# A change to a kernel

A Trainium2 kernel in raw Bass. Each change is traced through the code before it is run; then its result is given, and at the end why.

## The inputs

From the reference program:

~~~python
kernel_name = 'mk_adaln_d1_jaxref_r8_610ca8'
~~~

The reference program's inputs, by name, type and shape:

~~~text
L0_attn_hidden_states: float32 [1, 1024, 512]
L0_attn_scales_q: float32 [4, 4096]
L0_attn_scales_k: float32 [4, 1024]
L0_attn_scales_v: float32 [4, 1024]
L0_attn_scales_o: float32 [32, 512]
L0_attn_qw_q: int32 [512, 4096]
L0_attn_qw_k: int32 [512, 1024]
L0_attn_qw_v: int32 [512, 1024]
L0_attn_qw_o: int32 [4096, 512]
L0_ffn_W_gate: float16 [1792, 512]
L0_ffn_W_up: float16 [1792, 512]
L0_ffn_W_down: float16 [512, 1792]
L0_c: float32 [1, 512]
L0_wmod: float32 [512, 3072]
~~~

## The kernel

This version passes the check below. Parts that the changes do not touch are left out, as marked.

~~~python
from contextlib import ExitStack
from concourse import mybir
ALU = mybir.AluOpType
ACT = mybir.ActivationFunctionType
AX = mybir.AxisListType
F32 = mybir.dt.float32
F32R = mybir.dt.float32r
BF16 = mybir.dt.bfloat16
F16 = mybir.dt.float16
I32 = mybir.dt.int32
P = 128
S, H = 1024, 512
NH, NKV, HD = 32, 8, 128
HPG = NH // NKV
M = 1792
KT = H // P
ST = S // P
QB = 512
NB = S // QB
TPB = QB // P
UNITS = NB * HPG
TILES = UNITS * TPB
JOBS = 2 + 2 * HPG
JWK, JWV, JWQ, JWO = 0, 1, 2, 2 + HPG
SCALE = float(HD) ** -0.5
EPS = 1e-5
ZERO = 8.0
MT = M // P
NSMALL = 256
def f32(ap):
    return ap.bitcast(F32)
class Allocator:
    def __init__(self, nc, ctx):
        self.nc, self.ctx = nc, ctx
    def sbuf(self, name, shape, dt=F32):
        return self.ctx.enter_context(self.nc.sbuf_tensor(name, shape, dt))
    def sbuf_shared(self, name, shape, shared_shape=None):
        with self.nc.sbuf_tensor(name + "_place", shared_shape or shape, F32) as place:
            pass
        return self.sbuf(name, shape, F32R), place
    def psum(self, name, shape, dt=F32):
        return self.ctx.enter_context(self.nc.psum_tensor(name, shape, dt))
    def sem(self, name):
        return self.ctx.enter_context(self.nc.semaphore(name))
class Normalise:
    def __init__(self, al, tag, x, xn, z, shift, scale1, ident, hT_hi, hT_lo):
        self.x, self.xn, self.z, self.shift, self.scale1 = x, xn, z, shift, scale1
        self.ident, self.hT_hi, self.hT_lo = ident, hT_hi, hT_lo
        (self.stats_done, self.aggr_done, self.var_done, self.std_done, self.rstd_done, self.xn_done, self.turned,
         self.modulated, self.hi_done, self.lo_done) = (
            al.sem(tag + n) for n in ("stats_done", "aggr_done", "var_done", "std_done", "rstd_done", "xn_done",
                                      "turned", "modulated", "hi_done", "lo_done"))
    def use(self, banks, columns=None):
        self.banks = banks
        if columns is not None:
            self.stats, self.mv, self.var, self.std, self.rstd, self.fix = columns
    def tokens_dve(self, dve, b):
# ... lines 58 to 78 left out
        for i in tiles:
            dve.tensor_scalar(self.xn[:, i, :], x[:, i, :], mv[:, i, 0:1], rstd[:, i:i + 1],
                              ALU.subtract, ALU.mult).then_inc(self.xn_done, 1)
    def root_act(self, act, b):
        half = slice(b * TPB, (b + 1) * TPB)
        act.wait_ge(self.var_done, b + 1)
        act.activation(self.std[:, half], self.var[:, half], ACT.Sqrt).then_inc(self.std_done, 1)
    def piece_pe(self, pe, n):
        b, kt = n // KT, n % KT
        if kt == 0:
            pe.wait_ge(self.xn_done, (b + 1) * TPB)
        banks = len(self.banks)
        if n >= banks:
            pe.wait_ge(self.modulated, n - banks + 1)
        for t in range(TPB):
            mm = pe.transpose(self.banks[n % banks][:, t * P:(t + 1) * P],
                              self.xn[:, b * TPB + t, kt * P:(kt + 1) * P], self.ident[:, :])
        mm.then_inc(self.turned, 1)
    def piece_act(self, act, n):
        b, kt = n // KT, n % KT
        act.wait_ge(self.turned, n + 1)
        if n >= 2:
            act.wait_ge(self.lo_done, n - 1)
        act.activation(self.z[:, n % 2, :], self.banks[n % len(self.banks)], ACT.Identity,
                       bias=self.shift[:, kt:kt + 1], scale=self.scale1[:, kt:kt + 1]).then_inc(self.modulated, 1)
        act.wait_ge(self.modulated, n + 1)
        act.copy(self.hT_hi[:, kt, b * QB:(b + 1) * QB], self.z[:, n % 2, :]).then_inc(self.hi_done, 1)
    def piece_lo(self, eng, n):
        b, kt = n // KT, n % KT
        c = slice(b * QB, (b + 1) * QB)
        eng.wait_ge(self.hi_done, n + 1)
        eng.tensor_tensor(self.hT_lo[:, kt, c], self.z[:, n % 2, :], f32(self.hT_hi[:, kt, c]),
                          ALU.subtract).then_inc(self.lo_done, 1)
def chunks_of(n):
    b, t = n // (HPG * TPB), n % TPB
    first = n if b == 0 else HPG * TPB + 2 * (n - HPG * TPB)
    width = b * TPB + t + 1
    return [(first + k, TPB * k, min(TPB, width - TPB * k)) for k in range(b + 1)]
CHUNKS = HPG * TPB * 3
def attention_phase(nc, hT_hi, hT_lo, acc, ident, masks, kT_hi, kT_lo, pT_hi, pT_lo, x, z2, norm2, gates, mod_cols, raw,
                    raw_loaded, ffn_dram, x_dram, wmod_dram, c_dram,
                    wjobs, sjobs, cos_dram, sin_dram, ident_dram, masks_dram, r_scratch):
    identb, maskb = masks[:, 0, :], masks[:, 1, :]
    ctx = ExitStack()
    with ctx:
        al = Allocator(nc, ctx)
        sbuf, psum, sem = al.sbuf, al.psum, al.sem
        cosT, sinT = sbuf("cosT", [P, S]), sbuf("sinT", [P, S])
        v_hi, v_lo = sbuf("v_hi", [P, ST, HD], F32R), sbuf("v_lo", [P, ST, HD], F32R)
        kv_parts = [al.sbuf_shared(n, [P, KT, HD], [P, H]) for n in ("wk_hi", "wk_lo", "wv_hi", "wv_lo")]
        q_parts = [[al.sbuf_shared(f"wq_{n}{h}", [P, KT, HD], [P, H]) for n in ("hi", "lo")] for h in range(HPG)]
        (wk_hi, wk_lo, wv_hi, wv_lo), kv_places = [x[0] for x in kv_parts], [x[1] for x in kv_parts]
        wq_hi, wq_lo = [x[0][0] for x in q_parts], [x[1][0] for x in q_parts]
# ... lines 132 to 144 left out
        r_spread = z2
# ... lines 146 to 148 left out
        row_recip = sbuf("row_recip", [P, 2, TPB])
        ps = psum("ps", [P, 8, 512])
        SCORES = [ps[:, 0:2, :].rearrange("p a n -> p (a n)"), ps[:, 2:4, :].rearrange("p a n -> p (a n)")]
        TURN, CTX, PROJ = [ps[:, 4, :], ps[:, 5, :]], ps[:, 6, :], ps[:, 7, :]
# ... lines 153 to 159 left out
        norm = Normalise(al, "n1_", x, xn, z, mod1[:, 0:KT], mod1[:, KT:2 * KT], ident, hT_hi, hT_lo)
        norm.use(TURN, columns)
        norm2.use(TURN, columns)
        MOD2 = [(2, kv_places, roped_k[:, 0, :]),
                (5, kv_places, roped_k[:, 1, :]),
                (3, q_places[0], w_scale[:, 0, :]),
                (4, q_places[1], w_scale[:, 1, :])]
        MOD2_LOAD, MOD2_SUM = (0, 3, 4, 5), (2, 4, 6, 7)
        c_loaded, consts_loaded, wmod_loaded = sem("c_loaded"), sem("consts_loaded"), sem("wmod_loaded")
        x_loaded = [sem(f"x_loaded{b}") for b in range(NB)]
        silu_done, ones_ready = sem("silu_done"), sem("ones_ready")
        mod1_sums, mod1_ready, mod1_copied = sem("mod1_sums"), sem("mod1_ready"), sem("mod1_copied")
        mod2_loaded, mod2_sums, mod2_ready, mod2_steps = (
            sem(n) for n in ("mod2_loaded", "mod2_sums", "mod2_ready", "mod2_steps"))
        x_again = [sem(f"x_again{b}") for b in range(NB)]
        gate_ready, gate_copied = sem("gate_ready"), sem("gate_copied")
        residual_scaled = [sem("residual_scaled_pool"), sem("residual_scaled_dve")]
        residual_added = [sem(f"residual_added{b}") for b in range(NB)]
        tables_loaded = sem("tables_loaded")
        w_loaded = [sem("w_loaded0"), sem("w_loaded1")]
        w_dequant, w_hi_done, w_lo_done = sem("w_dequant"), sem("w_hi_done"), sem("w_lo_done")
        k_proj, k_swapped, k_cos, k_sin, k_roped, k_hi_done, k_lo_done = (
            sem(n) for n in ("k_proj", "k_swapped", "k_cos", "k_sin", "k_roped", "k_hi_done", "k_lo_done"))
        v_proj, v_copied, v_turned, v_hi_done, v_lo_done = (
            sem(n) for n in ("v_proj", "v_copied", "v_turned", "v_hi_done", "v_lo_done"))
        q_proj, q_swapped, q_cos, q_sin, q_roped, q_hi_done, q_lo_done = (
            sem(n) for n in ("q_proj", "q_swapped", "q_cos", "q_sin", "q_roped", "q_hi_done", "q_lo_done"))
        scores_ready, min_ready, probs_ready = sem("scores_ready"), sem("min_ready"), sem("probs_ready")
        turn_ready, turn_hi, turn_lo = sem("turn_ready"), sem("turn_hi"), sem("turn_lo")
        recip_ready, r_stored, r_loaded = sem("recip_ready"), sem("r_stored"), sem("r_loaded")
        ctx_ready, ctx_scaled, ctx_hi_done, ctx_lo_done = (
            sem(n) for n in ("ctx_ready", "ctx_scaled", "ctx_hi_done", "ctx_lo_done"))
        out_ready, out_added = sem("out_ready"), sem("out_added")
        block = ctx.enter_context(nc.Block())
        PV_AT = (0, 2)
        OUT_AT = HPG + 1
        OUT_SLOTS = ((0, 1), (0, 2), (1, 0), (1, 1))
        def over_groups(body):
            for g in range(NKV):
                body(g, g == 0, g == NKV - 1)
        JOBS_IN = ([], [], [JWO], [JWO + 1, JWO + 2], [JWO + 3, JWQ], [JWK, JWQ + 1], [JWV, JWQ + 2], [JWQ + 3])
        AHEAD = JWO
        def jobs_in(g, u, last):
            before = sum(len(x) for x in JOBS_IN[:u])
            jobs = []
            for i, k in enumerate(JOBS_IN[u]):
                if k >= JWO:
                    jobs.append((g, k, AHEAD + g * JOBS + before + i, (before + i) % 2))
                elif not last:
                    jobs.append((g + 1, k, AHEAD + g * JOBS + before + i, (before + i) % 2))
            return jobs
        def all_jobs(g, last):
            return [j for u in range(UNITS) for j in jobs_in(g, u, last)]
        def out_tile(g, u, t, first):
            if u == 0:
                return None if first else (1, t, g * ST - TPB + t, CTX)
            if (u - OUT_AT, t) in OUT_SLOTS:
                i = OUT_SLOTS.index((u - OUT_AT, t))
                return 0, i, g * ST + i, PROJ
            return None
        def q_quarters(u, t, last):
            if last and u + 2 >= UNITS:
                return []
            if u == OUT_AT:
                return {3: [0, 1, 2, 3]}.get(t, [])
            if u == OUT_AT + 1:
                return {2: [0, 1], 3: [2, 3]}.get(t, [])
            return {1: [0, 1], 2: [2], 3: [3]}.get(t, [])
        def ctx_split_slot(u):
            return (u + 2, 2) if u == HPG else (u + 2, 0)
        def w_parts(k):
            if k == JWK:
                hi, lo = wk_hi, wk_lo
            elif k == JWV:
                hi, lo = wv_hi, wv_lo
            elif k < JWO:
                hi, lo = wq_hi[k - JWQ], wq_lo[k - JWQ]
            else:
                return wo_hi[k - JWO][:, :], wo_lo[k - JWO][:, :]
            return hi[:, :, :].rearrange("p t n -> p (t n)"), lo[:, :, :].rearrange("p t n -> p (t n)")
        def turned_parts(n, j0, nj):
            b, t = n // (HPG * TPB), n % TPB
            at = j0 + TPB * (1 - b)
            return pT_hi[:, at:at + nj, t * P:(t + 1) * P], pT_lo[:, at:at + nj, t * P:(t + 1) * P]
        def chunk(bank, nj):
            return TURN[bank][:, 0:nj * P].rearrange("p (j q) -> p j q", q=P)
        KEYS, VALUES = [ps[:, 0, :], ps[:, 1, :]], [ps[:, 2, :], ps[:, 3, :]]
        GATE_ROWS = [PROJ, TURN[1]]
        VTURN = ps[:, 4:6, :].rearrange("p a n -> p (a n)")
        def gate_tile(eng, i, scaled):
            eng.tensor_tensor(acc[:, i, :], acc[:, i, :], gates[:, 0, :], ALU.mult).then_inc(scaled, 1)
        def add_x(eng, i, scaled, count, done):
            eng.wait_ge(scaled, count)
            eng.tensor_tensor(acc[:, i, :], acc[:, i, :], x[:, i, :], ALU.add).then_inc(done, 1)
        @block.sync
        def _(sp):
            def load_job(g, k, slot):
                sp.dma_start(w_int[:, slot, :], wjobs[g, k]).then_inc(w_loaded[slot], 16)
                sp.dma_start(w_scale[:, slot, :], sjobs[g, k].partition_broadcast(P)).then_inc(w_loaded[slot], 16)
            def spread_recip(g, u):
                sp.wait_ge(recip_ready, g * UNITS + u + 1)
                sp.dma_start(r_scratch[u % 2].rearrange("(t p) -> p t", p=P), row_recip[:, u % 2, :],
                             allow_slow_non_contiguous=True).then_inc(r_stored, 16)
                sp.wait_ge(r_stored, (g * UNITS + u + 1) * 16)
                sp.dma_start(r_spread[:, u % 2, :], r_scratch[u % 2].partition_broadcast(P)).then_inc(r_loaded, 16)
            def load_x(b, loaded):
                sp.dma_start(x[:, b * TPB:(b + 1) * TPB, :],
                             x_dram[b * QB:(b + 1) * QB, :].rearrange("(t p) n -> p t n", p=P)).then_inc(loaded[b], 16)
            def load_mod2(j):
                col, places, _ = MOD2[j]
                for kt in range(KT):
                    sp.dma_start(places[kt][:, :], wmod_dram[kt * P:(kt + 1) * P, col * H:(col + 1) * H])\
                        .then_inc(mod2_loaded, 16)
            sp.dma_start(c_col[:, :], c_dram).then_inc(c_loaded, 16)
            load_x(0, x_loaded)
            for j, w in enumerate((w_shift, w_scale1)):
                sp.dma_start(w[:, :, :], wmod_dram[:, j * H:(j + 1) * H].rearrange("(t p) n -> p t n", p=P))\
                    .then_inc(wmod_loaded, 16)
            sp.dma_start(ident[:, :], ident_dram).then_inc(consts_loaded, 16)
            sp.dma_start(masks[:, :, :], masks_dram).then_inc(consts_loaded, 16)
            load_job(0, 0, 0)
            load_x(1, x_loaded)
            for k in range(1, AHEAD):
                if k >= 2:
                    sp.wait_ge(w_dequant, k - 1)
                load_job(0, k, k % 2)
                if k == 1:
                    sp.dma_start(cosT[:, :], cos_dram).then_inc(tables_loaded, 16)
                    sp.dma_start(sinT[:, :], sin_dram).then_inc(tables_loaded, 16)
            for g, k, number, slot in all_jobs(0, False)[:2]:
                sp.wait_ge(w_dequant, number - 1)
                load_job(g, k, slot)
            def body(g, first, last):
                jobs = [(x[0], x[1]) for x in all_jobs(g, last)[2:]]
                if not last:
                    jobs += [(g + 1, JWO), (g + 1, JWO + 1)]
                for u in range(UNITS):
                    for _, _, number, slot in jobs_in(g, u, last):
                        if jobs:
                            sp.wait_ge(w_dequant, number + 1)
                            load_job(*jobs.pop(0), slot)
                    spread_recip(g, u)
                    if last and u in MOD2_LOAD:
                        j = MOD2_LOAD.index(u)
                        if j == 0:
                            sp.wait_ge(v_proj, NKV * NB)
                        elif j == 1:
                            sp.wait_ge(mod2_sums, KT)
                        else:
                            sp.wait_ge(q_proj, g * UNITS + HPG + 2 * (j - 1))
                        load_mod2(j)
                if last:
                    sp.wait_ge(ctx_ready, NKV * UNITS)
                    for b in range(NB):
                        load_x(b, x_again)
                    for s in range(2):
                        sp.dma_start(raw[:, s, :], ffn_dram[s]).then_inc(raw_loaded[s], 16)
            for g in range(NKV):
                body(g, g == 0, g == NKV - 1)
        @block.gpsimd
        def _(pool):
            pool.memset(ones[:, :], 1.0).then_inc(ones_ready, 1)
            def w_lo(number, k, slot):
                hi, lo = w_parts(k)
                pool.wait_ge(w_hi_done, number + 1)
                pool.tensor_tensor(lo, w_full[:, slot, :], f32(hi), ALU.subtract).then_inc(w_lo_done, 1)
            def q_add(unit):
                pool.wait_ge(q_sin, unit + 1)
                pool.tensor_tensor(roped[:, :], cosed, sined, ALU.add).then_inc(q_roped, 1)
            def ctx_lo_part(g, u):
                pool.wait_ge(ctx_hi_done, g * UNITS + u + 1)
                pool.tensor_tensor(ctx_lo[:, u % HPG, :], ctx_full[:, :], f32(ctx_hi[:, u % HPG, :]),
                                   ALU.subtract).then_inc(ctx_lo_done, 1)
            w_lo(0, 0, 0)
            for n in range(KT):
# ... lines 335 to 373 left out
        def _(act):
            def w_hi(number, k, slot):
                act.wait_ge(w_dequant, number + 1)
                act.copy(w_parts(k)[0], w_full[:, slot, :]).then_inc(w_hi_done, 1)
            def swap_halves(src):
                act.copy(swapped[0:64, :], src[64:128, :])
                return act.copy(swapped[64:128, :], src[0:64, :])
            def q_swap(unit, src):
                act.wait_ge(q_proj, unit + 1)
                swap_halves(src).then_inc(q_swapped, 1)
            def q_hi(unit, u):
                act.wait_ge(q_roped, unit + 1)
                act.copy(qT_hi[:, u % 2, :], roped[:, :]).then_inc(q_hi_done, 1)
            def turn(g, n):
                for c, j0, nj in chunks_of(n):
                    act.wait_ge(turn_ready, g * CHUNKS + c + 1)
                    act.copy(turned_parts(n, j0, nj)[0], chunk(c % 2, nj)).then_inc(turn_hi, 1)
            def ctx_hi_part(g, u):
                act.wait_ge(ctx_scaled, g * UNITS + u + 1)
                if u == HPG:
                    act.wait_ge(out_ready, g * ST + TPB)
                act.copy(ctx_hi[:, u % HPG, :], ctx_full[:, :]).then_inc(ctx_hi_done, 1)
            def k_swap(g, half):
                act.wait_ge(k_proj, g * NB + half + 1)
                if half:
                    act.wait_ge(k_sin, g * NB + half)
                swap_halves(KEYS[half]).then_inc(k_swapped, 1)
            def k_hi(g, half):
                act.wait_ge(k_roped, g * NB + half + 1)
                act.copy(kT_hi[:, half * QB:(half + 1) * QB], roped_k[:, half, :]).then_inc(k_hi_done, 1)
            def v_copy(g, half):
                act.wait_ge(v_proj, g * NB + half + 1)
                act.copy(vT[:, half * QB:(half + 1) * QB], VALUES[half]).then_inc(v_copied, 1)
            def v_hi_part(g):
                act.wait_ge(v_turned, g + 1)
                act.copy(v_hi[:, :, :].rearrange("p t d -> p (t d)"), VTURN).then_inc(v_hi_done, 1)
            act.wait_ge(c_loaded, 16)
            act.activation(c_silu[:, :], c_col[:, :], ACT.Silu).then_inc(silu_done, 1)
# ... lines 412 to 436 left out
            def body(g, first, last):
                for n in range(TILES):
                    u, t = n // TPB, n % TPB
                    width = (u // HPG * TPB + t + 1) * P
                    more = not (last and u == UNITS - 1)
                    if t == 0 and more:
                        q_swap(g * UNITS + u + 1, PROJ)
                    if n >= 2:
                        turn(g, n - 2)
                    act.wait_ge(min_ready, g * TILES + n + 1)
                    act.activation(probs[:, n % 2, 0:width], SCORES[n % 2][:, 0:width], ACT.Exp,
                                   bias=neg_max[:, n % 2:n % 2 + 1], scale=-1.0,
                                   accum_out=row_sum[:, u % 2, t:t + 1]).then_inc(probs_ready, 1)
                    if t == 1 and more:
                        q_hi(g * UNITS + u + 1, u + 1)
                    for w in range(UNITS):
                        if ctx_split_slot(w) == (u, t):
                            ctx_hi_part(g, w)
                    jobs = jobs_in(g, u, last)
                    if 2 <= t < 2 + len(jobs):
                        _, k, number, slot = jobs[t - 2]
                        w_hi(number, k, slot)
                ctx_hi_part(g, UNITS - 2)
                if not last:
                    k_swap(g + 1, 0)
                    k_swap(g + 1, 1)
                turn(g, TILES - 2)
                if not last:
                    k_hi(g + 1, 0)
                    v_copy(g + 1, 0)
                turn(g, TILES - 1)
                if not last:
                    k_hi(g + 1, 1)
                    v_copy(g + 1, 1)
                ctx_hi_part(g, UNITS - 1)
                if not last:
                    v_hi_part(g + 1)
                else:
                    for j in range(2):
                        act.wait_ge(gate_ready, j + 1)
                        act.copy(gates[:, j, :], GATE_ROWS[j]).then_inc(gate_copied, 1)
                    norm2.root_act(act, 0)
                    for n in range(KT):
# ... lines 480 to 483 left out
        def _(dve):
            def dequant(g, k, number, slot, count):
                dve.wait_ge(w_loaded[slot], count * 32)
                if not (isinstance(number, int) and number < 2):
                    dve.wait_ge(w_lo_done, number - 1)
                dve.scalar_tensor_tensor(out=w_full[:, slot, :], in0=w_int[:, slot, :], scalar=-ZERO,
                                         in1=w_scale[:, slot, :], op0=ALU.add, op1=ALU.mult).then_inc(w_dequant, 1)
            def q_rope(unit, u, src, first=False):
                c = slice(u // HPG * QB, (u // HPG + 1) * QB)
                dve.wait_ge(q_swapped, unit + 1)
                if not first:
                    dve.wait_ge(q_roped, unit)
                dve.scalar_tensor_tensor(out=cosed, in0=src, scalar=-SCALE, in1=cosT[:, c],
                                         op0=ALU.mult, op1=ALU.mult).then_inc(q_cos, 1)
                dve.scalar_tensor_tensor(out=sined, in0=swapped[:, :], scalar=-SCALE, in1=sinT[:, c],
                                         op0=ALU.mult, op1=ALU.mult).then_inc(q_sin, 1)
            def q_lo_part(unit, u):
                dve.wait_ge(q_hi_done, unit + 1)
                dve.tensor_tensor(qT_lo[:, u % 2, :], roped[:, :], f32(qT_hi[:, u % 2, :]),
                                  ALU.subtract).then_inc(q_lo_done, 1)
            def k_rope(g, half):
                c = slice(half * QB, (half + 1) * QB)
                i = g * NB + half + 1
                dve.wait_ge(k_swapped, i)
                dve.tensor_tensor(roped_k[:, half, :], KEYS[half], cosT[:, c], ALU.mult).then_inc(k_cos, 1)
                if not isinstance(g, int) or g:
                    dve.wait_ge(q_roped, g * UNITS + 1)
                dve.tensor_tensor(sined, swapped[:, :], sinT[:, c], ALU.mult).then_inc(k_sin, 1)
                dve.wait_ge(k_cos, i)
                dve.wait_ge(k_sin, i)
                dve.tensor_tensor(roped_k[:, half, :], roped_k[:, half, :], sined, ALU.add).then_inc(k_roped, 1)
                dve.wait_ge(k_roped, i)
            def k_lo_part(g, half):
                c = slice(half * QB, (half + 1) * QB)
                dve.wait_ge(k_hi_done, g * NB + half + 1)
                dve.tensor_tensor(kT_lo[:, c], roped_k[:, half, :], f32(kT_hi[:, c]),
                                  ALU.subtract).then_inc(k_lo_done, 1)
            def v_lo_part(g):
                dve.wait_ge(v_hi_done, g + 1)
                dve.tensor_tensor(v_lo[:, :, :].rearrange("p t d -> p (t d)"), VTURN,
                                  f32(v_hi[:, :, :].rearrange("p t d -> p (t d)")), ALU.subtract).then_inc(v_lo_done, 1)
            def turn(g, n):
                for c, j0, nj in chunks_of(n):
                    hi, lo = turned_parts(n, j0, nj)
                    dve.wait_ge(turn_hi, g * CHUNKS + c + 1)
                    dve.tensor_tensor(lo, chunk(c % 2, nj), f32(hi), ALU.subtract).then_inc(turn_lo, 1)
            def recip(g, u):
                dve.wait_ge(probs_ready, g * TILES + (u + 1) * TPB)
                dve.reciprocal(row_recip[:, u % 2, :], row_sum[:, u % 2, :]).then_inc(recip_ready, 1)
            def ctx_scale(g, u):
                dve.wait_ge(ctx_ready, g * UNITS + u + 1)
                dve.wait_ge(r_loaded, (g * UNITS + u + 1) * 16)
                dve.wait_ge(ctx_lo_done, g * UNITS + u + 1)
                dve.tensor_tensor(ctx_full[:, :], CTX, r_spread[:, u % 2, :], ALU.mult).then_inc(ctx_scaled, 1)
            def out_add(number, tile, src):
                dve.wait_ge(out_ready, number + 1)
                dve.tensor_tensor(acc[:, tile, :], src, acc[:, tile, :], ALU.add).then_inc(out_added, 1)
            def weigh(rows, kt, total, sums, count):
                if kt == 0:
                    dve.tensor_scalar(total, rows, c_silu[:, kt:kt + 1], None, ALU.mult).then_inc(sums, 1)
                else:
                    dve.wait_ge(sums, count)
                    dve.scalar_tensor_tensor(out=total, in0=rows, scalar=c_silu[:, kt:kt + 1], in1=total,
                                             op0=ALU.mult, op1=ALU.add).then_inc(sums, 1)
            def mod2_sum(j, kt):
                _, places, total = MOD2[j]
                dve.wait_ge(mod2_loaded, 16 * (j + 1) * KT)
                weigh(places[kt][:, :], kt, total, mod2_sums, j * KT + kt)
            def mod2_columns():
                gates, rest = slice(0, 2 * KT), slice(2 * KT, 3 * KT)
                dve.wait_ge(mod2_ready, 1)
                dve.tensor_scalar(mod_sign[:, :], PROJ[:, gates], 0.0, 2.0, ALU.is_ge, ALU.mult).then_inc(mod2_steps, 1)
                dve.tensor_scalar(mod_mag[:, :], PROJ[:, gates], -1.0, None, ALU.mult).then_inc(mod2_steps, 1)
                dve.tensor_copy(mod_cols[:, rest], PROJ[:, rest]).then_inc(mod2_steps, 1)
                dve.tensor_scalar(mod_cols[:, 3 * KT:4 * KT], PROJ[:, 3 * KT:4 * KT], 1.0, None,
                                  ALU.add).then_inc(mod2_steps, 1)
                dve.wait_ge(mod2_steps, 4)
                dve.tensor_tensor(mod_mag[:, :], mod_mag[:, :], PROJ[:, gates], ALU.max).then_inc(mod2_steps, 1)
                dve.wait_ge(mod2_steps, 5)
                dve.tensor_scalar(mod_mag[:, :], mod_mag[:, :], 0.25, None, ALU.max).then_inc(mod2_steps, 1)
                dve.wait_ge(mod2_steps, 6)
                dve.scalar_tensor_tensor(out=mod_cols[:, gates], in0=mod_sign[:, :], scalar=-1.0, in1=mod_mag[:, :],
                                         op0=ALU.add, op1=ALU.mult).then_inc(mod2_steps, 1)
            dve.wait_ge(x_loaded[0], 16)
            norm.tokens_dve(dve, 0)
# ... lines 569 to 597 left out
            def body(g, first, last):
                pending = None
                for n in range(TILES):
# ... lines 601 to 603 left out
                    if t == 0 and u:
                        recip(g, u - 1)
                    dve.wait_ge(scores_ready, g * TILES + n + 1)
                    dve.tensor_reduce(neg_max[:, n % 2:n % 2 + 1], SCORES[n % 2][:, 0:width], AX.X,
                                      ALU.min).then_inc(min_ready, 1)
# ... lines 609 to 643 left out
                dve.tensor_tensor(ctx_lo[:, HPG - 1, :], ctx_full[:, :], f32(ctx_hi[:, HPG - 1, :]),
                                  ALU.subtract).then_inc(ctx_lo_done, 1)
                if not last:
                    v_lo_part(g + 1)
# ... lines 648 to 668 left out
        def _(pe):
            def projected(out, w_hi, w_lo, b, tiles=range(KT)):
                c = slice(b * QB, (b + 1) * QB)
                for kt in tiles:
                    pe.matmul(out, w_hi[:, kt, :], hT_hi[:, kt, c], start=(kt == 0), stop=False)
                    pe.matmul(out, w_hi[:, kt, :], hT_lo[:, kt, c], start=False, stop=False)
                    mm = pe.matmul(out, w_lo[:, kt, :], hT_hi[:, kt, c], start=False, stop=(kt == KT - 1))
                return mm
            def scores(g, n):
                u, t = n // TPB, n % TPB
                i = (u // HPG) * TPB + t
                out = SCORES[n % 2]
                if t == 0:
                    pe.wait_ge(q_lo_done, g * UNITS + u + 1)
                if n == 0:
                    pe.wait_ge(k_lo_done, (g + 1) * NB)
                elif n >= 2:
                    pe.wait_ge(probs_ready, g * TILES + n - 1)
                width = (i + 1) * P
                q = slice(t * P, (t + 1) * P)
                for c0 in range(0, width, 512):
                    c = slice(c0, c0 + max(NSMALL, min(512, width - c0)))
                    pe.matmul(out[:, c], qT_hi[:, u % 2, q], kT_hi[:, c], start=True, stop=False)
                    pe.matmul(out[:, c], qT_hi[:, u % 2, q], kT_lo[:, c], start=False, stop=False)
                    pe.matmul(out[:, c], qT_lo[:, u % 2, q], kT_hi[:, c], start=False, stop=(c0 + 512 < width))
                pe.matmul(out[:, i * P:(i + 1) * P], identb, maskb, start=False, stop=True).then_inc(scores_ready, 1)
            def turn(g, n):
                pe.wait_ge(probs_ready, g * TILES + n + 1)
                for c, j0, nj in chunks_of(n):
                    if c >= 2:
                        pe.wait_ge(turn_lo, g * CHUNKS + c - 1)
                    else:
                        pe.wait_ge(v_lo_done, g + 1)
                    for j in range(nj):
                        mm = pe.transpose(TURN[c % 2][:, j * P:(j + 1) * P],
                                          probs[:, n % 2, (j0 + j) * P:(j0 + j + 1) * P], ident[:, :])
                    mm.then_inc(turn_ready, 1)
            def times_v(g, u, side):
                b = u // HPG
                last_chunk = chunks_of(u * TPB + 2 * side + 1)[-1][0]
                pe.wait_ge(turn_lo, g * CHUNKS + last_chunk + 1)
                if u == 0 and side == 0:
                    pe.wait_ge(out_added, 1 + g * ST)
                elif side == 0:
                    pe.wait_ge(ctx_scaled, g * UNITS + u)
                c = slice(side * 2 * P, (side + 1) * 2 * P)
                tiles = b * TPB + 2 * side + 2
                for j in range(tiles):
                    at = j + TPB * (1 - b)
                    pe.matmul(CTX[:, c], v_hi[:, j, :], pT_hi[:, at, c], start=(j == 0), stop=False)
                    pe.matmul(CTX[:, c], v_hi[:, j, :], pT_lo[:, at, c], start=False, stop=False)
                    mm = pe.matmul(CTX[:, c], v_lo[:, j, :], pT_hi[:, at, c], start=False, stop=(j == tiles - 1))
                if side == 1:
                    mm.then_inc(ctx_ready, 1)
            def project_out(tt, out):
                q = slice(tt * P, (tt + 1) * P)
                for h in range(HPG):
                    pe.matmul(out, ctx_hi[:, h, q], wo_hi[h][:, :], start=(h == 0), stop=False)
                    pe.matmul(out, ctx_hi[:, h, q], wo_lo[h][:, :], start=False, stop=False)
                    mm = pe.matmul(out, ctx_lo[:, h, q], wo_hi[h][:, :], start=False, stop=(h == HPG - 1))
                mm.then_inc(out_ready, 1)
            def keys(g):
                for half in range(NB):
                    projected(KEYS[half], wk_hi, wk_lo, half).then_inc(k_proj, 1)
            def values(g, half):
                if half == 0 and not (isinstance(g, int) and g == 0):
                    pe.wait_ge(probs_ready, g * TILES)
                projected(VALUES[half], wv_hi, wv_lo, half).then_inc(v_proj, 1)
            def turn_values(g):
                pe.wait_ge(v_copied, (g + 1) * NB)
                for j in range(ST):
                    mm = pe.transpose(VTURN[:, j * P:(j + 1) * P], vT[:, j * P:(j + 1) * P], ident[:, :])
                mm.then_inc(v_turned, 1)
            def mod_columns(out, sums, ready):
                for j, rows in enumerate(sums):
                    for kt in range(KT):
                        mm = pe.matmul(out[:, j * KT + kt:j * KT + kt + 1], rows[:, kt * P:(kt + 1) * P], ones[:, :],
                                       start=True, stop=True)
                mm.then_inc(ready, 1)
            pe.wait_ge(ones_ready, 1)
            pe.wait_ge(mod1_sums, 2 * KT)
# ... lines 750 to 771 left out
            def output(g, u, t, first):
                tile = out_tile(g, u, t, first)
                if tile is not None:
                    b, i, number, bank = tile
                    if i == 0:
                        pe.wait_ge(ctx_lo_done, 1 + (g * UNITS + HPG if b == 0 else g * UNITS))
                    if b == 0 and i in (0, 2):
                        pe.wait_ge(q_cos, g * UNITS + u + 2)
                    elif i:
                        pe.wait_ge(out_added, 1 + number)
                    project_out(i, bank)
            def queries(g, u, t, last):
                quarters = q_quarters(u, t, last)
                if quarters:
                    w = (u + 2) % UNITS
                    if quarters[0] == 0:
# ... lines 788 to 791 left out
                        if u + 2 >= UNITS:
                            k = JWQ + w % HPG
                            number = [x[2] for x in all_jobs(g, last) if x[1] == k][0]
                            pe.wait_ge(w_lo_done, number + 1)
                    mm = projected(PROJ, wq_hi[w % HPG], wq_lo[w % HPG], w // HPG, quarters)
                    if quarters[-1] == KT - 1:
                        mm.then_inc(q_proj, 1)
            def body(g, first, last):
                for n in range(TILES):
# ... lines 801 to 803 left out
                    elif not last:
                        pe.wait_ge(probs_ready, g * TILES + n)
                        keys(g + 1)
                    if u and t in PV_AT:
                        times_v(g, u - 1, PV_AT.index(t))
                    if u:
                        output(g, u, t, first)
                    queries(g, u, t, last)
                    if not u:
                        output(g, u, t, first)
                    if n:
                        turn(g, n - 1)
                if not last:
                    values(g + 1, 0)
                turn(g, TILES - 1)
                if last:
                    pe.wait_ge(mod2_sums, len(MOD2) * KT)
                    pe.wait_ge(out_added, 1 + g * ST + TPB)
                    mod_columns(PROJ, [total for _, _, total in MOD2], mod2_ready)
                times_v(g, UNITS - 1, 0)
                times_v(g, UNITS - 1, 1)
                if not last:
                    values(g + 1, 1)
                    scores(g + 1, 0)
                    pe.wait_ge(turn_lo, (g + 1) * CHUNKS)
                    turn_values(g + 1)
                else:
                    pe.wait_ge(mod2_steps, 7)
                    for j in range(2):
                        for kt in range(KT):
                            col = mod_cols[:, j * KT + kt:j * KT + kt + 1]
                            mm = pe.matmul(GATE_ROWS[j][:, kt * P:(kt + 1) * P], col.to_broadcast([P, P]), ident[:, :],
                                           start=True, stop=True)
                        mm.then_inc(gate_ready, 1)
                    pe.wait_ge(ctx_lo_done, 1 + NKV * UNITS)
                    for i in range(TPB):
                        project_out(i, ps[:, i, :])
                    pe.wait_ge(gate_copied, 2)
# ... lines 842 to 844 left out
def ffn_phase(nc, hT_hi, hT_lo, x, norm2, gate, raw, loaded, ffn_dram, out_dram):
    ctx = ExitStack()
    with ctx:
        al = Allocator(nc, ctx)
        sbuf, psum, sem = al.sbuf, al.psum, (lambda n: al.sem("ffn_" + n))
# ... lines 850 to 860 left out
        PAIRS = MT // 2
        norm2.use([ps[:, 4 + k, :] for k in range(KT)])
        def over_steps(eng, body, first=0, after=None):
            for b in range(NB):
                for i in range(first):
                    for s in range(2):
                        body(b, i, s)
                with eng.Fori(first, PAIRS - 1) as i:
                    for s in range(2):
                        body(b, i, s)
                for s in range(2):
                    body(b, PAIRS - 1, s)
                if after is not None:
                    after(b)
        @block.sync
        def _(sp):
            def body(b, i, s):
                if isinstance(i, int):
                    if b == NB - 1:
                        return
                    i_next = 0
                else:
                    i_next = i + 1
                sp.wait_ge(down_cast, b * MT + i * 2 + s + 1)
                sp.dma_start(raw[:, s, :], ffn_dram[i_next * 2 + s]).then_inc(loaded[s], 16)
            over_steps(sp, body)
            for i in range(ST):
                sp.wait_ge(added, i + 1)
                sp.dma_start(out_dram[i * P:(i + 1) * P, :], x[:, i, :]).then_inc(stored, 16)
            sp.wait_ge(stored, 16 * ST)
        @block.gpsimd
        def _(pool):
            for n in range(KT, NB * KT):
                norm2.piece_lo(pool, n)
        @block.scalar
        def _(act):
            for n in range(KT, NB * KT):
                norm2.piece_act(act, n)
            def body(b, i, s):
                m = b * MT + i * 2 + s
                act.wait_ge(gate_up, m + 1)
                act.activation(gated[:, s, :], ps[:, 2 * s, :], ACT.Silu).then_inc(silued, 1)
                act.wait_ge(product, m + 1)
                act.copy(mid_hi[s][:, :], mid[:, s, :]).then_inc(hi_done, 1)
            over_steps(act, body)
        @block.vector
        def _(dve):
            def cast_gu(count, s):
                dve.wait_ge(loaded[s], count * 16)
                dve.tensor_copy(w_gu[s][:, :, :].rearrange("p a n -> p (a n)"), raw[:, s, 0:2 * H]).then_inc(gu_cast, 1)
            def cast_down(s):
                dve.tensor_copy(w_down[s][:, :], raw[:, s, 2 * H:3 * H]).then_inc(down_cast, 1)
            def body(b, i, s):
# ... lines 914 to 924 left out
                dve.tensor_tensor(mid_lo[s][:, :], mid[:, s, :], f32(mid_hi[s][:, :]),
                                  ALU.subtract).then_inc(lo_done, 1)
            def after(b):
                dve.wait_ge(down, (b + 1) * MT)
                for t in range(TPB):
                    i = b * TPB + t
                    dve.tensor_tensor(fin[:, t, :], ps[:, 4 + t, :], gate, ALU.mult).then_inc(scaled, 1)
                    dve.wait_ge(scaled, i + 1)
                    dve.tensor_tensor(x[:, i, :], x[:, i, :], fin[:, t, :], ALU.add).then_inc(added, 1)
# ... lines 934 to 938 left out
        def _(pe):
            for n in range(KT, NB * KT):
                norm2.piece_pe(pe, n)
            def project(b, i, s):
# ... lines 943 to 949 left out
                for a in range(2):
                    for kt in range(KT):
                        pe.matmul(ps[:, 2 * s + a, :], w_gu[s][:, a * KT + kt, :], hT_hi[:, kt, c],
                                  start=(kt == 0), stop=False)
                        mm = pe.matmul(ps[:, 2 * s + a, :], w_gu[s][:, a * KT + kt, :], hT_lo[:, kt, c],
                                       start=False, stop=(kt == KT - 1))
                mm.then_inc(gate_up, 1)
            def project_down(m, s, first=False, last=False):
                pe.wait_ge(lo_done, m + 1)
                for t in range(TPB):
                    q = slice(t * P, (t + 1) * P)
                    pe.matmul(ps[:, 4 + t, :], mid_hi[s][:, q], w_down[s][:, :], start=first, stop=False)
                    mm = pe.matmul(ps[:, 4 + t, :], mid_lo[s][:, q], w_down[s][:, :], start=False, stop=last)
                mm.then_inc(down, 1)
            def body(b, i, s):
                project(b, i, s)
                m = b * MT + i * 2 + s
                if isinstance(i, int) and i == 0 and s == 0:
                    return
                first = isinstance(i, int) and i == 0
                if first and not b:
                    pe.wait_ge(norm2.modulated, NB * KT)
                if first and b:
                    pe.wait_ge(added, b * TPB)
                project_down(m - 1, 1 - s, first=first)
            def after(b):
                project_down((b + 1) * MT - 1, 1, last=True)
            over_steps(pe, body, first=1, after=after)
def build(nc, x, wmod, c, wjobs, sjobs, ffn, cos, sin, ident_dram, masks_dram, r_scratch, out):
    ctx = ExitStack()
    with ctx:
# ... lines 981 to 983 left out
        ident = al.sbuf("ident", [P, P])
# ... lines 985 to 988 left out
        with nc.sbuf_tensor("raw", [P, 2, 3 * H], F16) as raw:
# ... lines 990 to 998 left out
def kernel(L0_attn_hidden_states, L0_attn_scales_q, L0_attn_scales_k, L0_attn_scales_v, L0_attn_scales_o,
# ... lines 1000 to 1004 left out
    def by_head(w, heads):
        return w.reshape(-1, P, heads, HD).transpose(2, 1, 0, 3).reshape(heads, P, -1)
    def scale_by_head(s, heads):
        return s.reshape(KT, heads, HD).transpose(1, 0, 2).reshape(heads, H)
    def jobs(k, v, q, o):
        return np.ascontiguousarray(np.concatenate(
            [k[:, None], v[:, None], q.reshape(NKV, HPG, *q.shape[1:]), o.reshape(NKV, HPG, *o.shape[1:])], axis=1))
    def array(a):
        return np.asarray(a)
# ... lines 1014 to 1017 left out
    def ffn_side(w):
        return w.reshape(MT, P, KT, P).transpose(0, 3, 2, 1).reshape(MT, P, H)
# ... lines 1020 to 1034 left out
    aps = {n: nc.dram_tensor("in_" + n, a.shape, mybir.dt.from_np(a.dtype), kind="ExternalInput").ap()
           for n, a in arrays.items()}
    r_scratch = nc.dram_tensor("r_scratch", (2, QB), F32, kind="Internal").ap()
    out = nc.dram_tensor("out", (S, H), F32, kind="ExternalOutput").ap()
# ... lines 1039 to 1043 left out
~~~

## The check

Each version is built for the chip and then run in the instruction-level simulator with its race detector on. The run must end, and the outputs must be finite and agree with the reference within bounds. A version can fail by a data race, a semaphore race, a deadlock, NaN or inf, wrong values, a read of memory that it has not written, or a refusal by the build. The simulator fills memory that was never written with NaN and refuses most reads of bytes that still belong to an earlier tile.

## Change 1, to the kernel above

~~~diff
--- before.py
+++ after.py
@@ -115,6 +115,14 @@
     width = b * TPB + t + 1
     return [(first + k, TPB * k, min(TPB, width - TPB * k)) for k in range(b + 1)]
 CHUNKS = HPG * TPB * 3
+def bank_uses():
+    uses = []
+    for n in range(TILES):
+        uses += [("T", c) for c, _, _ in chunks_of(n)]
+        if n and n % TPB == 0:
+            uses.append(("R", n // TPB - 1))
+    return uses + [("R", UNITS - 1)]
+USES = bank_uses()
 def attention_phase(nc, hT_hi, hT_lo, acc, ident, masks, kT_hi, kT_lo, pT_hi, pT_lo, x, z2, norm2, gates, mod_cols, raw,
                     raw_loaded, ffn_dram, x_dram, wmod_dram, c_dram,
                     wjobs, sjobs, cos_dram, sin_dram, ident_dram, masks_dram, r_scratch):
@@ -186,7 +194,7 @@
             sem(n) for n in ("q_proj", "q_swapped", "q_cos", "q_sin", "q_roped", "q_hi_done", "q_lo_done"))
         scores_ready, min_ready, probs_ready = sem("scores_ready"), sem("min_ready"), sem("probs_ready")
         turn_ready, turn_hi, turn_lo = sem("turn_ready"), sem("turn_hi"), sem("turn_lo")
-        recip_ready, r_stored, r_loaded = sem("recip_ready"), sem("r_stored"), sem("r_loaded")
+        recip_ready, r_turned, r_copied = sem("recip_ready"), sem("r_turned"), sem("r_copied")
         ctx_ready, ctx_scaled, ctx_hi_done, ctx_lo_done = (
             sem(n) for n in ("ctx_ready", "ctx_scaled", "ctx_hi_done", "ctx_lo_done"))
         out_ready, out_added = sem("out_ready"), sem("out_added")
@@ -241,6 +249,18 @@
             b, t = n // (HPG * TPB), n % TPB
             at = j0 + TPB * (1 - b)
             return pT_hi[:, at:at + nj, t * P:(t + 1) * P], pT_lo[:, at:at + nj, t * P:(t + 1) * P]
+        def bank_of(kind, number):
+            return (USES.index((kind, number))) % 2
+        def wait_bank(eng, g, kind, number):
+            at = USES.index((kind, number))
+            if at < 2 and g == 0:
+                return
+            before, k = USES[at - 2]
+            gb = g if at >= 2 else g - 1
+            if before == "T":
+                eng.wait_ge(turn_lo, gb * CHUNKS + k + 1)
+            else:
+                eng.wait_ge(r_copied, gb * UNITS + k + 1)
         def chunk(bank, nj):
             return TURN[bank][:, 0:nj * P].rearrange("p (j q) -> p j q", q=P)
         KEYS, VALUES = [ps[:, 0, :], ps[:, 1, :]], [ps[:, 2, :], ps[:, 3, :]]
@@ -256,12 +276,6 @@
             def load_job(g, k, slot):
                 sp.dma_start(w_int[:, slot, :], wjobs[g, k]).then_inc(w_loaded[slot], 16)
                 sp.dma_start(w_scale[:, slot, :], sjobs[g, k].partition_broadcast(P)).then_inc(w_loaded[slot], 16)
-            def spread_recip(g, u):
-                sp.wait_ge(recip_ready, g * UNITS + u + 1)
-                sp.dma_start(r_scratch[u % 2].rearrange("(t p) -> p t", p=P), row_recip[:, u % 2, :],
-                             allow_slow_non_contiguous=True).then_inc(r_stored, 16)
-                sp.wait_ge(r_stored, (g * UNITS + u + 1) * 16)
-                sp.dma_start(r_spread[:, u % 2, :], r_scratch[u % 2].partition_broadcast(P)).then_inc(r_loaded, 16)
             def load_x(b, loaded):
                 sp.dma_start(x[:, b * TPB:(b + 1) * TPB, :],
                              x_dram[b * QB:(b + 1) * QB, :].rearrange("(t p) n -> p t n", p=P)).then_inc(loaded[b], 16)
@@ -298,7 +312,6 @@
                         if jobs:
                             sp.wait_ge(w_dequant, number + 1)
                             load_job(*jobs.pop(0), slot)
-                    spread_recip(g, u)
                     if last and u in MOD2_LOAD:
                         j = MOD2_LOAD.index(u)
                         if j == 0:
@@ -387,7 +400,12 @@
             def turn(g, n):
                 for c, j0, nj in chunks_of(n):
                     act.wait_ge(turn_ready, g * CHUNKS + c + 1)
-                    act.copy(turned_parts(n, j0, nj)[0], chunk(c % 2, nj)).then_inc(turn_hi, 1)
+                    act.copy(turned_parts(n, j0, nj)[0], chunk(bank_of("T", c), nj)).then_inc(turn_hi, 1)
+            def r_copy(g, u):
+                act.wait_ge(r_turned, g * UNITS + u + 1)
+                if g or u >= 2:
+                    act.wait_ge(ctx_scaled, g * UNITS + u - 1)
+                act.copy(r_spread[:, u % 2, :], TURN[bank_of("R", u)]).then_inc(r_copied, 1)
             def ctx_hi_part(g, u):
                 act.wait_ge(ctx_scaled, g * UNITS + u + 1)
                 if u == HPG:
@@ -443,6 +461,8 @@
                         q_swap(g * UNITS + u + 1, PROJ)
                     if n >= 2:
                         turn(g, n - 2)
+                    if u and t == 2:
+                        r_copy(g, u - 1)
                     act.wait_ge(min_ready, g * TILES + n + 1)
                     act.activation(probs[:, n % 2, 0:width], SCORES[n % 2][:, 0:width], ACT.Exp,
                                    bias=neg_max[:, n % 2:n % 2 + 1], scale=-1.0,
@@ -465,6 +485,7 @@
                     k_hi(g + 1, 0)
                     v_copy(g + 1, 0)
                 turn(g, TILES - 1)
+                r_copy(g, UNITS - 1)
                 if not last:
                     k_hi(g + 1, 1)
                     v_copy(g + 1, 1)
@@ -526,13 +547,15 @@
                 for c, j0, nj in chunks_of(n):
                     hi, lo = turned_parts(n, j0, nj)
                     dve.wait_ge(turn_hi, g * CHUNKS + c + 1)
-                    dve.tensor_tensor(lo, chunk(c % 2, nj), f32(hi), ALU.subtract).then_inc(turn_lo, 1)
+                    dve.tensor_tensor(lo, chunk(bank_of("T", c), nj), f32(hi), ALU.subtract).then_inc(turn_lo, 1)
             def recip(g, u):
                 dve.wait_ge(probs_ready, g * TILES + (u + 1) * TPB)
+                if g or u >= 2:
+                    dve.wait_ge(r_turned, g * UNITS + u - 1)
                 dve.reciprocal(row_recip[:, u % 2, :], row_sum[:, u % 2, :]).then_inc(recip_ready, 1)
             def ctx_scale(g, u):
                 dve.wait_ge(ctx_ready, g * UNITS + u + 1)
-                dve.wait_ge(r_loaded, (g * UNITS + u + 1) * 16)
+                dve.wait_ge(r_copied, g * UNITS + u + 1)
                 dve.wait_ge(ctx_lo_done, g * UNITS + u + 1)
                 dve.tensor_tensor(ctx_full[:, :], CTX, r_spread[:, u % 2, :], ALU.mult).then_inc(ctx_scaled, 1)
             def out_add(number, tile, src):
@@ -696,13 +719,20 @@
                 pe.wait_ge(probs_ready, g * TILES + n + 1)
                 for c, j0, nj in chunks_of(n):
                     if c >= 2:
-                        pe.wait_ge(turn_lo, g * CHUNKS + c - 1)
+                        wait_bank(pe, g, "T", c)
                     else:
                         pe.wait_ge(v_lo_done, g + 1)
                     for j in range(nj):
-                        mm = pe.transpose(TURN[c % 2][:, j * P:(j + 1) * P],
+                        mm = pe.transpose(TURN[bank_of("T", c)][:, j * P:(j + 1) * P],
                                           probs[:, n % 2, (j0 + j) * P:(j0 + j + 1) * P], ident[:, :])
                     mm.then_inc(turn_ready, 1)
+            def turn_recips(g, u):
+                pe.wait_ge(recip_ready, g * UNITS + u + 1)
+                wait_bank(pe, g, "R", u)
+                for t in range(TPB):
+                    mm = pe.transpose(TURN[bank_of("R", u)][:, t * P:(t + 1) * P],
+                                      row_recip[:, u % 2, t:t + 1].to_broadcast([P, P]), ident[:, :])
+                mm.then_inc(r_turned, 1)
             def times_v(g, u, side):
                 b = u // HPG
                 last_chunk = chunks_of(u * TPB + 2 * side + 1)[-1][0]
@@ -813,9 +843,12 @@
                         output(g, u, t, first)
                     if n:
                         turn(g, n - 1)
+                    if u and t == 1:
+                        turn_recips(g, u - 1)
                 if not last:
                     values(g + 1, 0)
                 turn(g, TILES - 1)
+                turn_recips(g, UNITS - 1)
                 if last:
                     pe.wait_ge(mod2_sums, len(MOD2) * KT)
                     pe.wait_ge(out_added, 1 + g * ST + TPB)
@@ -826,9 +859,12 @@
                     values(g + 1, 1)
                     scores(g + 1, 0)
                     pe.wait_ge(turn_lo, (g + 1) * CHUNKS)
+                    pe.wait_ge(r_copied, (g + 1) * UNITS)
                     turn_values(g + 1)
                 else:
                     pe.wait_ge(mod2_steps, 7)
+                    pe.wait_ge(turn_lo, (g + 1) * CHUNKS)
+                    pe.wait_ge(r_copied, (g + 1) * UNITS)
                     for j in range(2):
                         for kt in range(KT):
                             col = mod_cols[:, j * KT + kt:j * KT + kt + 1]
~~~

### Trace

1. Hunks in order.
- `bank_uses`/`USES`: a static list of uses of the two TURN banks (ps banks 4 and 5).
- Semaphores: `r_stored` and `r_loaded` go; `r_turned` and `r_copied` come.
- `bank_of`, `wait_bank`: the bank is the index in `USES` mod 2, and the wait is on the use two places back.
- SP: `spread_recip` and its call go, with the waits on `recip_ready` and `r_stored`.
- ACT: `turn` takes its bank from `bank_of`; `r_copy` is new, at t == 2 and in the tail.
- DVE: `turn` bank; `recip` waits on `r_turned`; `ctx_scale` waits on `r_copied`.
- PE: `turn` uses `wait_bank`; `turn_recips` is new at t == 1 and in the tail; two waits come before `turn_values` and two before the gate matmuls.

2. The table. UNITS = 8, TILES = 32, CHUNKS = 48. `USES` begins T0..T4, R0, T5..T8, R1. In the second half tile 16 gives T16, T17, R3. It ends T46, T47, R7, for 48 + 8 = 56 entries. 56 is even, so parity carries over groups, and `USES[-2]`, `USES[-1]` are T47 and R7, the last uses of banks 0 and 1. PE runs `turn(g, n - 1)` and then `turn_recips(g, u - 1)` at n = 4u+1, so tile 4u's chunks come first and then R(u-1). That is the table's order. ACT at n = 4u+2 runs `turn(g, 4u)` and then `r_copy(g, u - 1)`, the same order.

3. Can a bank be overwritten early? Use T5: index 6, two back is T4 at index 4, waited by `turn_lo` >= 5. T6 at index 7 has R0 two back, waited by `r_copied` >= 1. R3 follows T16, T17, so it waits for T16's `turn_lo`. `turn_lo` follows `turn_hi`, so both readers are covered. Chunks 0 and 1 wait for `v_lo_done`, and `turn_values` before it waits for all `turn_lo` and `r_copied` of the previous group. The gate rows use TURN[1] and have the same two waits. No collision remains on these banks.

4. Values and legality. `row_recip[:, u % 2, t:t + 1].to_broadcast([P, P])` is SBUF fp32 with partitions in dim 0. Its transpose has in every output row the column's values over p, so bank column t*128+p holds the reciprocal of token p of tile t. This is the layout that `"(t p) -> p t"` gave. PE writes PSUM; ACT reads 512 fp32 from one bank and writes `r_spread` in SBUF. The Trainium skill's PSUM page allows both.

5. Slots. `recip(g, u)` rewrites `row_recip` slot u % 2 after `r_turned` >= g*8+u-1, which is unit u-2. For g = 1, u = 0 that is 7, unit 6 of group 0. `r_copy` rewrites `r_spread` after `ctx_scaled` >= g*8+u-1, also unit u-2. `z2` is taken by norm2 later; ACT's `ctx_hi_part(g, UNITS - 1)` waits for the last `ctx_scaled` first. Both slots are ordered.

6. Can it hang? For u = 5, PE at n = 21 waits in `turn_recips(g, 4)` for `recip_ready` (DVE at n = 20) and for tile 20's first `turn_lo`. ACT at n = 22 gives `turn_hi` for that tile before `r_copy`. DVE must reach its `turn` of tile 20 without first waiting for `ctx_ready` of unit 4, which PE produces at n = 22. DVE's order there is in lines 609 to 643, left out. The printed lines show no cycle. The tail is like it: R7 needs T46's `turn_lo` and `recip(g, 7)`, and ACT's `r_copy(g, 7)` stands before `k_hi(g + 1, 1)`. DVE's order is again unseen.

7. What else did the removed block order? In the last group SP issues `load_mod2(j)` at u = 0, 3, 4, 5. The old `spread_recip(g, u)` made SP wait for `recip_ready` of unit u, which DVE gives at the start of its unit u+1. Data hazards first: j = 0 waits for `v_proj` of all groups, j = 1 for `mod2_sums` >= 4, j = 2 for `q_proj` g*8+6, j = 3 for g*8+8. Those cover the readers of the places themselves.

8. The count on `mod2_loaded` is another matter. DVE waits `16 * (j + 1) * KT`: 64, 128, 192, 256, with one semaphore for all four loads. `MOD2_SUM` names units 2, 4, 6, 7. Before the change, j = 2 was issued after `recip(g, 4)`, which DVE runs at unit 5, after the unit 4 sum and its wait for 128. Now what stands between j = 1 and j = 2 on SP? Jobs in the last group: four output weights, of which `[2:]` leaves two, loaded at u = 2 and u = 3. At u = 4 `jobs` is empty, so there is no `w_dequant` wait. Only `q_proj` >= g*8+6 remains, reached by PE at u = 3, t = 3.

9. So the four DMAs of j = 1 and the four of j = 2 can be in flight together, and nothing orders j = 2's increments after DVE's wait for 128. The Trainium skill's DMA page states that completion is not FIFO per issuing engine and that two in-flight DMAs on one semaphore can meet a wait early. Likewise j = 3 needs only `q_proj` g*8+8, reached by PE at u = 5, t = 3, before the wait for 192 in unit 6.

10. A reservation: the old code issued j = 3 after `recip(g, 5)`, at DVE's unit 6, t = 0. By the printed lines this was not clearly after the unit 6 wait for 192 either. The exact place of `mod2_sum` is in lines left out, so how strictly this counts is not certain. For j = 1 against j = 2, though, the change removes an order that did exist.

11. `raw` and `x_again` loads still wait for `ctx_ready` of all units, which PE gives after `turn_recips(g, 7)`. That holds.

12. Weighing. The bank schedule, slots and values close. A hang could come only from unseen DVE order. The fault on the printed lines is the lost pacing of `load_mod2`: the wait for 128 on `mod2_loaded` can be met by increments of the next load. The forecast is a semaphore race, with a pass quite possible.

Verdict before the run: it fails with a semaphore race (chance of passing: 45 in 100).

### Result

The version failed with a semaphore race.

~~~text
SemaphoreRace: DVE (I-5723) waits for semaphore $132 mod2_loaded >= 128, which can be met by SP (I-305) (incremented it to 80), SP (I-306) (incremented it to 96), SP (I-307) (incremented it to 112), SP (I-308) (incremented it to 128) and also by SP (I-310) (incremented it to 144), SP (I-311) (incremented it to 160), SP (I-312) (incremented it to 176), SP (I-313) (incremented it to 192): on hardware the wait may pass after either.
~~~

## Trying a fix

Steps 8 and 9 found this. I-305 to I-308 are load j = 1, reaching 128; I-310 to I-313 are j = 2, reaching 192. The wait of I-5723 belongs to j = 1. Loads 2 and 3 each need `mod2_sums` >= `j * KT`.

~~~diff
--- before.py
+++ after.py
@@ -320,4 +320,5 @@
                             sp.wait_ge(mod2_sums, KT)
                         else:
+                            sp.wait_ge(mod2_sums, j * KT)
                             sp.wait_ge(q_proj, g * UNITS + HPG + 2 * (j - 1))
                         load_mod2(j)
~~~

The counts 8 and 12 come after DVE's waits for 128 and 192, so later increments cannot meet those waits. By `MOD2_SUM`, loads 2 and 3 then follow units 4 and 6 and precede units 6 and 7; SP has no jobs left there, so no cycle appears. The `q_proj` wait still guards the places. The risk is a second fault in the new bank schedule, whose DVE order is partly left out, but a pass is likelier. Chance of passing: 83 in 100.

The patched version passed the check.

The run confirms that the `mod2_sums` wait cures the race; the patched version was not run on a chip. No run tested loads 2 and 3 apart. "each need `mod2_sums` >= `j * KT`" is too strong: the first sum of load j - 1, `(j - 1) * KT + 1`, follows the wait concerned. Waiting for all four sums also holds load `j` behind the last three of them; either count keeps load `j` from overlapping load `j - 1`. The forecast's unit order rests partly on left-out lines.

## Why change 1 failed

An increment that a wait did not count is safe when ordered after that wait, or after the increments it counted; here neither held. Settled from the tools' source, this rule decides. Before the change, `spread_recip(g, 4)` held SP until `recip(g, 4)` in DVE's unit 5, likely after the unit 4 sum. On a chip the wait could pass early, and `weigh` could then read weights not yet landed (not run).

The trace in hindsight. The forecast was right, by the true cause. Steps 8 and 9 decided it.

One slip, in step 1: "two waits come before `turn_values`". The diff adds one, on `r_copied`; the `turn_lo` wait was there already.

Step 9's second pair, j = 3 against the wait for 192, is likely a fault too, but the message does not name it; the patched version's wait orders that pair as well. Step 10's doubt rests on left-out lines: the earlier kernel passed, so something likely ordered that pair. Step 6's possible hang also rested on left-out DVE order; the patched version leaves DVE's code as change 1 made it and ran to the end.

To carry over. When a change removes a block that waits as well as moves data, list what those waits paced. Where several DMA loads share one counted semaphore, check that each load's increments are still ordered after the consumer's wait for the load before, or after the increments which that wait counts.
